# A change to a kernel

A Trainium2 kernel in raw Bass. Each change is traced through the code before it is run; then its result is given, and at the end why.

## The inputs

From the reference program:

~~~python
kernel_name = 'mk_xattn_seq_d4_seqx_r4_80d237'
~~~

The reference program's inputs, by name, type and shape:

~~~text
x: float32 [4, 512, 512]
ctx_2048: float32 [4, 512, 512]
mask_Bx1xSxS2_ff0: float32 [4, 1, 512, 512]
mask_1x1xSxS2_fc1: float32 [1, 1, 512, 512]
mask_Bx1xSxS2_ff1: float32 [4, 1, 512, 512]
L0_xattn_Wq: float32 [512, 512]
L0_xattn_bq: float32 [512]
L0_xattn_Wk: float32 [512, 128]
L0_xattn_bk: float32 [128]
L0_xattn_Wv: float32 [512, 128]
L0_xattn_bv: float32 [128]
L0_xattn_Wo: float32 [512, 512]
L0_xattn_bo: float32 [512]
L0_xattn_gamma: float32 [512]
L0_xattn_beta: float32 [512]
L1_xattn_ln1_s: float32 [512]
L1_xattn_ln1_b: float32 [512]
L1_xattn_w_qkv: float32 [512, 1536]
L1_xattn_b_qkv: float32 [1536]
L1_xattn_w_ao: float32 [512, 512]
L1_xattn_b_ao: float32 [512]
L1_xattn_ln2_s: float32 [512]
L1_xattn_ln2_b: float32 [512]
L1_xattn_w_q: float32 [512, 512]
L1_xattn_b_q: float32 [512]
L1_xattn_w_kv: float32 [512, 1024]
L1_xattn_b_kv: float32 [1024]
L1_xattn_w_co: float32 [512, 512]
L1_xattn_b_co: float32 [512]
L1_xattn_ln3_s: float32 [512]
L1_xattn_ln3_b: float32 [512]
L1_xattn_w1: float32 [512, 2048]
L1_xattn_b1: float32 [2048]
L1_xattn_w2: float32 [2048, 512]
L1_xattn_b2: float32 [512]
L2_xattn_ln1_w: float32 [512]
L2_xattn_ln1_b: float32 [512]
L2_xattn_ln2_w: float32 [512]
L2_xattn_ln2_b: float32 [512]
L2_xattn_maa_x: float32 [512]
L2_xattn_maa_w1: float32 [512, 160]
L2_xattn_maa_w2: float32 [5, 32, 512]
L2_xattn_maa_stack: float32 [1, 5, 512]
L2_xattn_time_decay: float32 [512]
L2_xattn_td_w1: float32 [512, 64]
L2_xattn_td_w2: float32 [64, 512]
L2_xattn_u: float32 [32, 16, 1]
L2_xattn_Wr: float32 [512, 512]
L2_xattn_Wk: float32 [512, 512]
L2_xattn_Wv: float32 [512, 512]
L2_xattn_Wg: float32 [512, 512]
L2_xattn_Wo: float32 [512, 512]
L2_xattn_gn_w: float32 [512]
L2_xattn_gn_b: float32 [512]
L2_xattn_ffn_maa_k: float32 [512]
L2_xattn_ffn_maa_r: float32 [512]
L2_xattn_Wfk: float32 [512, 512]
L2_xattn_Wfr: float32 [512, 512]
L2_xattn_Wfv: float32 [512, 512]
L3_xattn_ln1_w: float32 [512]
L3_xattn_ln1_b: float32 [512]
L3_xattn_ln2_w: float32 [512]
L3_xattn_ln2_b: float32 [512]
L3_xattn_maa_x: float32 [512]
L3_xattn_maa_w1: float32 [512, 160]
L3_xattn_maa_w2: float32 [5, 32, 512]
L3_xattn_maa_stack: float32 [5, 512]
L3_xattn_time_decay: float32 [512]
L3_xattn_decay_w1: float32 [512, 64]
L3_xattn_decay_w2: float32 [64, 512]
L3_xattn_faaaa: float32 [32, 16]
L3_xattn_Wr: float32 [512, 512]
L3_xattn_Wk: float32 [512, 512]
L3_xattn_Wv: float32 [512, 512]
L3_xattn_Wg: float32 [512, 512]
L3_xattn_Wo: float32 [512, 512]
L3_xattn_gn_w: float32 [512]
L3_xattn_gn_b: float32 [512]
L3_xattn_ffn_maa_k: float32 [512]
L3_xattn_ffn_maa_r: float32 [512]
L3_xattn_ffn_Wk: float32 [512, 512]
L3_xattn_ffn_Wr: float32 [512, 512]
L3_xattn_ffn_Wv: float32 [512, 512]
~~~

## The kernel

This version passes the check below. Parts that the changes do not touch are left out, as marked.

~~~python
from contextlib import ExitStack
import concourse.bass as bass
from concourse import mybir
F32 = mybir.dt.float32
F32R = mybir.dt.float32r
ALU = mybir.AluOpType
ACT = mybir.ActivationFunctionType
AX = mybir.AxisListType
P = 128
B, L, H = 4, 512, 512
C = H // P
FFN = 4
# ... lines 13 to 16 left out
LAG = 2
PSLOTS = LAG + 1
# ... lines 19 to 27 left out
BLOCKS = ['kv0', 'q0', 'o0', 'q1', 'k1', 'v1', 'o1', 'k2', 'v2', 'q2', 'o2',
# ... lines 29 to 37 left out
    def reach(self, *label):
        self.count += 1
        assert label not in self.marks, label
        self.marks[label] = self.count
        return self.sem, 1
    def when(self, *label):
        return self.sem, (self.known[label] if self.known is not None else 1)
class Ring:
    def __init__(self, known):
        self.labels, self.known = [], known
    def take(self, *label):
        self.labels.append(label)
        n = len(self.labels) - 1
        return RING0 + n % RING, self.labels[n - RING] if n >= RING else None
    def bank(self, *label):
        return RING0 + (self.known[label] if self.known is not None else 0) % RING
SIGNALS = ['tile_ready', 'scores_ready', 'context_ready', 'mlp_ready', 'vb_ready', 'reduced',
           'act_emptied', 'dve_emptied', 'exp_done', 'act_done', 'scores_taken', 'dve_done', 'inverse_done',
           'pool_done', 'normalised']
LOADS = ['x_in', 'xT_in', 'ctx_in', 'rows_in', 'mask0_in', 'mask1_in', 'mask2_in', 's0_in', 'mixers_in', 'stack0', 'stack1', 'x_stored']
def build(nc, a, known, samples=B):
    base = -(-nc.sbuf_base // 32) * 32
    top = nc.sbuf_usable_end
    def place(name, shape, offset, dt=F32):
        n = 1
        for s in shape[1:]:
            n *= s
        assert base + offset + 4 * n <= top, (name, offset + 4 * n)
        return nc.alloc_sbuf_tensor_at(name, shape, dt, offset=base + offset), offset + -(-4 * n // 32) * 32
    at = 0
    x, at = place('x', [P, C, H], at)
    ctxT, at = place('ctxT', [P, C, L], at)
    wring, at = place('wring', [P, WSLOTS, C * H], at)
    maskA, at = place('maskA', [P, C, L], at)
    maskB, at = place('maskB', [P, C, L], at)
    neg, at = place('neg', [P, C, L], at)
    khi0, _ = place('khi0', [P, L], at - 4 * C * L, F32R)
    klo0, _ = place('klo0', [P, L], at - 4 * (C - 1) * L, F32R)
    cols, at = place('cols', [P, C * len(VECTORS)], at)
    scaled, at = place('scaled', [P, 3 * C], at)
    ident, at = place('ident', [P, P], at)
    ones_block, at = place('ones_block', [P, P], at)
    permute, at = place('permute', [P, P], at)
    permute_back, at = place('permute_back', [P, P], at)
    gather, at = place('gather', [P, 4, 32], at)
    stats, at = place('stats', [P, C, 6], at)
    moments, at = place('moments', [P, C, 2], at)
    rstd, at = place('rstd', [P, C], at)
    varep, at = place('varep', [P, C], at)
    minus_half, at = place('minus_half', [P, 32], at)
    top_common = at
    rows, at = place('rows', [P, NROWS, H], at)
    srcT, at = place('srcT', [P, C, L], at)
    v1, at = place('v1', [P, C, H], at)
    v0, _ = place('v0', [P, C, 8, 32], at - 8192)
    oT, at = place('oT', [P, C, L], at)
# ... lines 94 to 100 stand in the diff
    hi, at = place('hi', [P, 4, L], at, F32R)
    lo, at = place('lo', [P, 4, L], at, F32R)
    row_max, at = place('row_max', [P, PSLOTS, C], at)
    row_sum, at = place('row_sum', [P, PSLOTS, C], at)
    row_inv, at = place('row_inv', [P, PSLOTS, C], at)
    at = top_common
    xa, at = place('xa', [P, C, L + 1], at)
    sx, at = place('sx', [P, C, L], at)
    mix, at = place('mix', [P, 4, C, L], at)
# ... lines 110 to 116 stand in the diff
    kT, at = place('kT', [P, 2, L], at)
    rT, at = place('rT', [P, 2, L], at)
    vT, at = place('vT', [P, 2, L], at)
    vhi, at = place('vhi', [P, 2, L], at, F32R)
    vlo, at = place('vlo', [P, 2, L], at, F32R)
    ruk, at = place('ruk', [P, 2, L], at)
    bonus, at = place('bonus', [P, 2, L], at)
    kvp, at = place('kvp', [P, 3, L], at)
    state, at = place('state', [P, 3, L + 1], at)
    prod, at = place('prod', [P, 3, L], at)
    recT, at = place('recT', [P, C, L], at)
    gT, at = place('gT', [P, C, L], at)
    pick, at = place('pick', [P, HS * P], at, F32R)
    mixers, at = place('mixers', [P, 2 * H], at)
    s0, at = place('s0', [P, C, HS], at)
    gsum, at = place('gsum', [P, C, 32], at)
    gsq, at = place('gsq', [P, C, 32], at)
    ginv, at = place('ginv', [P, C, 32], at)
    with ExitStack() as stack:
        ps = stack.enter_context(nc.psum_tensor('ps', [P, 8, 512], F32))
# ... lines 137 to 139 left out
        ring = Ring((known or {}).get('ring'))
        S = sig
        tile_ready, act_emptied, dve_emptied = S['tile_ready'], S['act_emptied'], S['dve_emptied']
        act_done, dve_done, pool_done = S['act_done'], S['dve_done'], S['pool_done']
        def col(name, c):
            return cols[:, COL[name] + c:COL[name] + c + 1]
        with nc.Block() as block:
            @block.sync
            def _(sp):
# ... lines 149 to 155 left out
        with nc.Block() as block:
            @block.gpsimd
            def _(pool):
                pool.memset(minus_half[:, :], -0.5).then_inc(sems['x_stored'], 16)
            @block.vector
            def _(dve):
# ... lines 162 to 168 left out
        def take(pe, *label):
            bank, before = ring.take(*label)
            if before is not None:
                evac_wait(pe, before)
            return ps[:, bank, :]
        uses = {b: n for n, b in enumerate(BLOCKS)}
        def weights(name):
            return wring[:, uses[name] % WSLOTS, :]
        def w_wait(pe, name):
            n = uses[name]
            pe.wait_ge(sems[f'w{n % WSLOTS}'], 16 * (n // WSLOTS + 1))
        loaded = [WSLOTS]
        def load_weights(sp, upto, freed):
            while loaded[0] <= uses[upto]:
                n = loaded[0]
                sp.wait_ge(*freed(BLOCKS[n - WSLOTS]))
# ... lines 185 to 189 left out
        for i in range(FFN):
            LAST[f'up_{i}'] = ('up', i, 3)
        for l in (2, 3):
# ... lines 193 to 202 stand in the diff
                    ready(fc)
                m = nc.tensor.matmul(tile, w[:, base_ + fc * H + oc * P:base_ + fc * H + (oc + 1) * P],
                                     src[:, fc, :], start=(fc == 0), stop=(fc == C - 1))
            if C - 1 in fcs:
                m.then_inc(*fin)
        def to_N(pe, tile, w, src, tc, n=H, base_=0, fin=None, ready=None):
            for fc in range(C):
                if ready is not None:
                    ready(fc)
                m = nc.tensor.matmul(tile[:, 0:n], src[:, fc, tc * P:(tc + 1) * P],
                                     w[:, fc * H + base_:fc * H + base_ + n], start=(fc == 0), stop=(fc == C - 1))
            m.then_inc(*fin)
# ... lines 215 to 218 left out
        def dve_normalise(dve, tag, tc, out):
            dve.wait_ge(*pool_done.when('rstd', tag, tc))
            nc.vector.tensor_scalar(out[:, tc, :], x[:, tc, :], moments[:, tc, 0:1], rstd[:, tc:tc + 1],
                                    ALU.subtract, ALU.mult).then_inc(*dve_done.reach('xn', tag, tc))
        def dve_norm(dve, tag, out, before, after=None):
# ... lines 224 to 231 left out
        def pool_norm(pool, tag, eps):
            for tc in range(C):
                pool.wait_ge(*dve_done.when('moments', tag, tc))
                nc.gpsimd.tensor_scalar(varep[:, tc:tc + 1], moments[:, tc, 1:2], 1.0, eps, ALU.mult, ALU.add)\
                    .then_inc(*pool_done.reach('varep', tag, tc))
                pool.wait_ge(*pool_done.when('varep', tag, tc))
                nc.gpsimd.tensor_tensor(rstd[:, tc:tc + 1], varep[:, tc:tc + 1], minus_half[:, 0:1], ALU.pow)\
                    .then_inc(*pool_done.reach('rstd', tag, tc))
        def pe_turn(pe, tag, src, what, wait, matrix=None):
            for c in range(C):
                tile = take(pe, what, tag, c)
                for t in range(C):
                    wait(pe, c, t)
                    m = nc.tensor.transpose(tile[:, t * P:(t + 1) * P], src[:, t, c * P:(c + 1) * P],
                                            (ident if matrix is None else matrix)[:, :])
                m.then_inc(*tile_ready.reach(what, tag, c))
        def pe_norm_turn(pe, tag, src):
            def wait(pe, c, t):
# ... lines 250 to 260 stand in the diff
                self.vblk, self.voff, self.qblk, self.kblk, self.koff = vblk, voff, qblk, kblk, koff
                self.src, self.oblk, self.bq, self.bk, self.scale, self.mask = src, oblk, bq, bk, scale, mask
                self.kt = 3 * hd
# ... lines 264 to 271 left out
            def parts(self, kind, g):
# ... lines 273 to 284 left out
        def pe_k(pe, A, g, fcs=range(C), tile=None, ready=None):
            label = ('k', A.tag) if A.shared else ('k', A.tag, g)
            tile = take(pe, *label) if tile is None else tile
            to_T(pe, tile, weights(A.kblk), A.src, 0 if A.shared else g, base_=A.koff, fcs=fcs, ready=ready,
                 fin=tile_ready.reach(*label) if C - 1 in fcs else None)
            return tile
        def pe_values(pe, A, tiles=range(C)):
            w_wait(pe, A.vblk)
            for tc in tiles:
                to_N(pe, take(pe, 'v', A.tag, tc), weights(A.vblk), A.src, tc, n=A.vcols, base_=A.voff,
                     fin=tile_ready.reach('v', A.tag, tc))
# ... lines 296 to 301 left out
        def pe_attention(pe, A):
# ... lines 303 to 319 left out
            for n in range(A.heads + LAG + 1):
# ... lines 321 to 324 left out
                first, final = (vg % 2 == 0, vg % 2 == 1) if A.shared else (True, True)
# ... lines 326 to 359 left out
            for tc in range(C):
                to_N(pe, take(pe, 'out', t, tc), weights(A.oblk), oT, tc, fin=tile_ready.reach('out', t, tc),
                     ready=(lambda fc: pe.wait_ge(*act_done.when('context', t, fc))) if tc == 0 else None)
# ... lines 363 to 396 left out
        def act_split(act, A, kind, g):
# ... lines 398 to 405 left out
            bias = scaled[:, t * C + g:t * C + g + 1] if kind == 'q' else col(A.bk, g)
# ... lines 407 to 413 left out
        def pool_split(pool, A, kind, g):
            t, s = A.tag, 0 if kind == 'q' else 1
            high, low = A.parts(kind, g)
# ... lines 417 to 481 left out
        def dve_attention(dve, A):
# ... lines 483 to 496 left out
            def add_max(n, qc):
                s = n % PSLOTS
                if A.shared:
                    dve.wait_ge(*S['scores_ready'].when(t, n, qc))
                    src, other, fin = ps[:, qc, :], A.mask[:, qc, :], S['scores_taken'].reach(t, n, qc)
                else:
                    dve.wait_ge(*S['scores_taken'].when(t, n, qc))
                    src, other, fin = probs[:, s, qc, :], neg[:, qc, :], dve_done.reach('sm', t, n, qc)
# ... lines 505 to 546 left out
        def pool_attention(pool, A):
# ... lines 548 to 555 left out
            for n in range(1, A.heads + 1):
# ... lines 557 to 563 left out
                for qc in range(C):
                    p = probs[:, (n - 1) % PSLOTS, qc, :]
                    nc.gpsimd.tensor_scalar(p, p, row_inv[:, (n - 1) % PSLOTS, qc:qc + 1], 1.0, ALU.mult, ALU.mult)\
                        .then_inc(*S['normalised'].reach(t, n - 1, qc))
        def pool_neg(pool, A):
# ... lines 569 to 571 left out
            ins = None
            for qc in range(C):
                ins = nc.gpsimd.tensor_scalar(neg[:, qc, :], A.mask[:, qc, :], -1.0, 10000.0, ALU.add, ALU.mult)
# ... lines 575 to 580 stand in the diff
            pe_norm_turn(pe, f'a{l}', xn2)
            w_wait(pe, f'small_{l}')
            small = weights(f'small_{l}')
            for part, (n0, rows_) in enumerate(((0, 128), (128, 32))):
                tile = take(pe, 'z', l, part)
                for fc in range(C):
                    if part == 0:
                        pe.wait_ge(*dve_done.when('xin', l, fc))
                    m = nc.tensor.matmul(tile[0:rows_, :], small[:, SMALL_MAA + fc * 160 + n0:SMALL_MAA + fc * 160 + n0 + rows_],
                                         mix[:, 0, fc, :], start=(fc == 0), stop=(fc == C - 1))
                m.then_inc(*tile_ready.reach('z', l, part))
            pe.wait_ge(sems['mixers_in'], 16 * (l - 1))
            def mixing(name, c):
                f = MIX_ROW[name]
                r, part = (32 * f, 0) if f < 4 else (0, 1)
                if c == 0:
                    pe.wait_ge(*act_emptied.when('z', l, part))
                tile = take(pe, 'mix', l, name, c)
                nc.tensor.matmul(tile, mixers[r:r + 32, part * H + c * P:part * H + (c + 1) * P], z[r:r + 32, part, :],
                                 start=True, stop=True).then_inc(*tile_ready.reach('mix', l, name, c))
            def project(hg, name, fcs=range(C), tile=None):
                if hg == 0:
                    w_wait(pe, f'{name}_{l}')
                tile = take(pe, f'{name}p', l, hg) if tile is None else tile
                to_T(pe, tile, weights(f'{name}_{l}'), mix[:, MIX_AT[name]], hg, fcs=fcs,
                     fin=tile_ready.reach(f'{name}p', l, hg) if C - 1 in fcs else None,
                     ready=(lambda fc: mix_wait(pe, l, name, fc)) if hg == 0 else None)
# ... lines 608 to 612 left out
            for fc in range(C):
                mix_wait(pe, l, 'w', fc)
# ... lines 615 to 634 left out
            def gate(c, fc, tile):
                if (c, fc) == (0, 0):
                    w_wait(pe, f'g_{l}')
                tile = take(pe, 'gp', l, c) if fc == 0 else tile
                to_T(pe, tile, weights(f'g_{l}'), mix[:, MIX_AT['g']], c, fcs=(fc,),
                     fin=tile_ready.reach('gp', l, c) if fc == C - 1 else None,
                     ready=(lambda fc: mix_wait(pe, l, 'g', fc)) if c == 0 else None)
# ... lines 642 to 657 left out
            for t in range(C * HS + lag):
                hg, j = divmod(t, HS)
                if t < C * HS:
# ... lines 661 to 667 left out
                    if hg + 1 < C and 1 <= j <= 12:
                        fc = (j - 1) % 4
# ... lines 670 to 678 left out
            def wait(pe, c, t):
                if c == 0:
                    pe.wait_ge(*act_done.when('rec', l, t))
            pe_turn(pe, l, recT, 'recN', wait, permute_back)
            def wait(pe, c, t):
# ... lines 684 to 722 stand in the diff
                    dve.wait_ge(*tile_ready.when('mix', l, name, c))
                    if name == 'k':
                        dve.wait_ge(*tile_ready.when('z', l, 1))
                    if name == 'g':
                        dve.wait_ge(*tile_ready.when('td', l))
                    nc.vector.scalar_tensor_tensor(mix[:, MIX_AT[name], c, :], ps[:, ring.bank('mix', l, name, c), :],
                                                   col(f'maa_{name}_{l}', c), sx[:, c, :], ALU.add, ALU.mult)\
                        .then_inc(*dve_emptied.reach('mix', l, name, c))
                    if c == C - 1 and name != 'g':
                        dve.wait_ge(*dve_emptied.when('mix', l, name, c))
                        m = mix[:, MIX_AT[name], c, :]
                        nc.vector.tensor_tensor(m, m, xa[:, c, 1:L + 1], ALU.add).then_inc(*dve_done.reach('mix', l, name, c))
            for name in 'wkvr':
                mixed(name)
            def heads_in(hg):
                s = hg % 2
                dve.wait_ge(*act_emptied.when('vp', l, hg))
# ... lines 740 to 745 left out
                dve.wait_ge(*act_emptied.when('rp', l, hg))
                dve.wait_ge(*act_emptied.when('kp', l, hg))
# ... lines 748 to 789 left out
            for tc in range(C):
                dve.wait_ge(*tile_ready.when('recN', l, tc))
                tile = ps[:, ring.bank('recN', l, tc), :]
                nc.vector.tensor_reduce(gsum[:, tc, :], heads(tile), AX.X, ALU.add).then_inc(*dve_done.reach('gsum', l, tc))
# ... lines 794 to 797 left out
            for tc in range(C):
                dve.wait_ge(*act_done.when('gsq', l, tc))
# ... lines 800 to 805 left out
            fin = small_step('gvar', *(dve_done.when('gsq', l, tc) for tc in range(C)))
            nc.vector.tensor_scalar(gsq[:, :, :], gsq[:, :, :], 1.0 / HS, 1e-5, ALU.mult, ALU.add).then_inc(*fin)
            fin = small_step('root_inverse', act_done.when('root', l))
            nc.vector.reciprocal(ginv[:, :, :], gsum[:, :, :]).then_inc(*fin)
            fin = small_step('root_other', dve_done.when('root_inverse', l))
            nc.vector.tensor_tensor(ginv[:, :, :], gsq[:, :, :], ginv[:, :, :], ALU.mult).then_inc(*fin)
            fin = small_step('root_twice', dve_done.when('root_other', l))
            nc.vector.tensor_tensor(ginv[:, :, :], ginv[:, :, :], gsum[:, :, :], ALU.add).then_inc(*fin)
            fin = small_step('ginv', dve_done.when('root_twice', l))
            nc.vector.reciprocal(ginv[:, :, :], ginv[:, :, :]).then_inc(*fin)
            dve.wait_ge(*dve_done.when('ginv', l))
# ... lines 817 to 834 stand in the diff
                nc.vector.tensor_tensor(recT[:, tc, :], ps[:, ring.bank('fv', l, tc), :], gT[:, tc, :], ALU.mult)\
                    .then_inc(*dve_emptied.reach('fv', l, tc))
                dve.wait_ge(*dve_emptied.when('fv', l, tc))
                nc.vector.tensor_tensor(x[:, tc, :], x[:, tc, :], recT[:, tc, :], ALU.add)\
# ... lines 839 to 845 left out
        def act_rwkv(act, l):
            act_norm(act, f'a{l}', xa, f'ln1_w_{l}', f'ln1_b_{l}', shift=1)
            for part, rows_ in enumerate((128, 32)):
                act.wait_ge(*tile_ready.when('z', l, part))
                nc.scalar.activation(z[0:rows_, part, :], ps[0:rows_, ring.bank('z', l, part), :], ACT.Tanh)\
                    .then_inc(*act_emptied.reach('z', l, part))
            act.wait_ge(*tile_ready.when('td', l))
            nc.scalar.activation(tdh[:, :], ps[0:64, ring.bank('td', l), :], ACT.Tanh).then_inc(*act_emptied.reach('td', l))
            for c in range(C):
                act.wait_ge(*tile_ready.when('decay', l, c))
                nc.scalar.activation(decay[:, c, :], ps[:, ring.bank('decay', l, c), :], ACT.Exp, bias=col(f'decay_{l}', c))\
                    .then_inc(*act_emptied.reach('decay', l, c))
            def heads_in(hg, names=('k', 'v', 'r')):
                s = hg % 2
                for name in names:
# ... lines 861 to 865 left out
                    nc.scalar.activation(out[:, s, :], ps[:, ring.bank(f'{name}p', l, hg), :], ACT.Copy)\
                        .then_inc(*act_emptied.reach(f'{name}p', l, hg))
            heads_in(0, 'k')
            for c in range(C):
                act.wait_ge(*act_emptied.when('decay', l, c))
                nc.scalar.activation(decay[:, c, :], decay[:, c, :], ACT.Exp, scale=-1.0).then_inc(*act_done.reach('w', l, c))
            heads_in(0, 'vr')
            act.wait_ge(sems['s0_in'], 16)
            for t in range(C * HS):
                hg, j = divmod(t, HS)
                if t >= 3:
                    act.wait_ge(*pool_done.when('prod', l, t - 3))
                nc.scalar.activation(state[:, t % 3, 0:1], s0[:, hg, j:j + 1], ACT.Copy).then_inc(*act_done.reach('s0', l, t))
                if j in (5, 9, 13) and hg + 1 < C:
                    heads_in(hg + 1, 'kvr'[j // 4 - 1])
                if j == 4 and hg > 0:
                    act.wait_ge(*S['context_ready'].when('rec', l, hg - 1))
                    nc.scalar.activation(recT[:, hg - 1, :], ps[:, OBANK, :], ACT.Copy).then_inc(*act_done.reach('rec', l, hg - 1))
                if hg == C - 1 and j % 4 == 3:
                    c = j // 4
                    act.wait_ge(*tile_ready.when('gp', l, c))
                    nc.scalar.activation(gT[:, c, :], ps[:, ring.bank('gp', l, c), :], ACT.Silu)\
# ... lines 888 to 898 stand in the diff
                    act.wait_ge(*dve_done.when('gsq', l, C - 1))
# ... lines 900 to 912 stand in the diff
                    .then_inc(*act_emptied.reach('fr', l, tc))
        def pool_rwkv(pool, l):
            def previous(tag, token):
                nc.gpsimd.tensor_copy(xa[:, :, 0:1], ctxT[:, :, token:token + 1]).then_inc(*pool_done.reach('prev', tag))
            pool_norm(pool, f'a{l}', 1e-5)
            previous(f'a{l}', 1)
            def add_xa(name, c):
                pool.wait_ge(*dve_emptied.when('mix', l, name, c))
                m = mix[:, MIX_AT[name], c, :]
                nc.gpsimd.tensor_tensor(m, m, xa[:, c, 1:L + 1], ALU.add).then_inc(*pool_done.reach('mix', l, name, c))
# ... lines 923 to 925 left out
            for t in range(C * HS):
                hg, j = divmod(t, HS)
                pool.wait_ge(*dve_done.when('scan', l, t))
                pool.wait_ge(*act_done.when('s0', l, t))
                if t >= 3:
                    pool.wait_ge(*S['reduced'].when(l, t - 3))
                nc.gpsimd.tensor_tensor(prod[:, t % 3, :], state[:, t % 3, 0:L], rT[:, hg % 2, :], ALU.mult)\
# ... lines 933 to 940 stand in the diff
                sp.sem_clear(sems[name])
            if name[0] == 'w':
                n = int(name[1])
                sp.dma_start(wring[:, n, :], a['blocks'][n]).then_inc(sems[name], 16)
                return
            src, dst = {'ctx_in': ('ctxT', ctxT), 'mask0_in': ('mask0', maskA), 'xT_in': ('xT', srcT)}[name]
            sp.dma_start(dst[:, :, :], a[src][index].rearrange('(c p) t -> p c t', p=P)).then_inc(sems[name], 16)
        with nc.Block() as block:
            @block.sync
            def _(sp):
# ... lines 951 to 953 left out
        with nc.Fori(0, samples) as b:
            with nc.Block() as block:
                @block.gpsimd
                def _(pool):
# ... lines 958 to 960 left out
            with nc.Block() as block:
                @block.tensor
                def _(pe):
# ... lines 964 to 966 left out
                    w_wait(pe, A2.kblk)
                    pe_k(pe, A2, 0)
                    pe_k(pe, A2, 1)
                    pe_values(pe, A2, (0, 1))
                    pe_norm_turn(pe, 'ln2', xn)
# ... lines 972 to 990 stand in the diff
                    up(0)
                    for i in range(1, FFN):
                        up(i)
                        down(i - 1)
                    down(FFN - 1)
# ... lines 996 to 998 left out
                def _(act):
                    act_attention(act, A0)
                    act_norm(act, 'ln1', srcT, 'ln1_s', 'ln1_b')
                    act_attention(act, A1)
                    act.wait_ge(sems['stack0'], stack_total(A1, 2))
                    act.wait_ge(sems['stack1'], stack_total(A1, 3))
                    act_split(act, A2, 'k', 0)
# ... lines 1006 to 1020 stand in the diff
                def _(dve):
                    dve_attention(dve, A0)
                    def affine(tc):
                        dve.wait_ge(*dve_done.when('xn', 'ln0', tc))
                        nc.vector.tensor_tensor(xn[:, tc, :], xn[:, tc, :], rows[:, 2, :], ALU.mult)\
                            .then_inc(*dve_done.reach('gamma', tc))
                        dve.wait_ge(*dve_done.when('gamma', tc))
                        nc.vector.tensor_tensor(x[:, tc, :], xn[:, tc, :], rows[:, 3, :], ALU.add)\
# ... lines 1029 to 1032 left out
                    for tc in range(C):
                        dve_normalise(dve, 'ln1', tc, xn)
                    dve_attention(dve, A1)
                    dve_norm(dve, 'ln2', xn, lambda tc: residual(dve, 1, tc))
# ... lines 1037 to 1042 stand in the diff
                        nc.vector.tensor_tensor(x[:, tc, :], ps[:, tc, :], x[:, tc, :], ALU.add)\
                            .then_inc(*dve_done.reach('x', 1, tc))
                        dve.wait_ge(*dve_done.when('x', 1, tc))
                    dve_norm(dve, 'a2', xn2, add_mlp)
# ... lines 1047 to 1053 left out
                def _(pool):
                    nc.gpsimd.memset(v0[:, :, :, :], 0.0).then_inc(*pool_done.reach('v0', 'clear'))
# ... lines 1056 to 1065 left out
                    pool_norm(pool, 'ln2', 1e-5)
                    pool_split(pool, A2, 'k', 0)
                    pool_split(pool, A2, 'k', 1)
# ... lines 1069 to 1077 stand in the diff
                def _(sp):
                    def load(dst, src, name):
                        sp.dma_start(dst, src).then_inc(sems[name], 16)
                    load(rows[:, 0:4, :], a['rows0'].unsqueeze(0).to_broadcast([P, 4, H]), 'rows_in')
# ... lines 1082 to 1111 left out
                    sp.wait_ge(*tile_ready.when('mix', 2, 'g', C - 1))
# ... lines 1113 to 1122 left out
                    fin = dve_done.when('x', 3, C - 1)
                    sp.wait_ge(*fin)
                    sp.dma_start(a['out'][b].rearrange('(c p) t -> p c t', p=P), x[:, :, :]).then_inc(sems['x_stored'], 16)
        with nc.Block() as block:
            @block.sync
            def _(sp):
# ... lines 1129 to 1205 left out
    for _ in range(2):
# ... lines 1207 to 1212 left out
~~~

## The check

Each version is built for the chip and then run in the instruction-level simulator with its race detector on. The run must end, and the outputs must be finite and agree with the reference within bounds. A version can fail by a data race, a semaphore race, a deadlock, NaN or inf, wrong values, a read of memory that it has not written, or a refusal by the build. The simulator fills memory that was never written with NaN and refuses most reads of bytes that still belong to an earlier tile.

## Change 1, to the kernel above

~~~diff
--- before.py
+++ after.py
@@ -94,7 +94,10 @@
     probs, at = place('probs', [P, PSLOTS, C, L], at)
     xn, _ = place('xn', [P, C, H], at - 4 * PSLOTS * C * L)
     pT, at = place('pT', [P, 4, C, L], at)
-    hidden, _ = place('hidden', [P, 2, C, L], at - 4 * 4 * C * L)
+    hidden, _ = place('hidden', [P, C, L], at - 4 * (4 + PSLOTS - 1) * C * L)
+    hidden_hi, _ = place('hidden_hi', [P, 2, C, L], at - 4 * 4 * C * L, F32R)
+    hidden_lo, _ = place('hidden_lo', [P, 2, C, L], at - 4 * 2 * C * L, F32R)
+    mlp_w, _ = place('mlp_w', [P, 2, 2, C * H], at, F32R)
     qstack, at = place('qstack', [96, 2, 4, L], at, F32R)
     kstack, at = place('kstack', [96, 2, 4, L], at, F32R)
     split, at = place('split', [P, 2, L], at)
@@ -110,7 +113,9 @@
     xn2, _ = place('xn2', [P, C, H], at - 16 * C * L)
     centred, _ = place('centred', [P, C, H], at - 16 * C * L)
     squared, _ = place('squared', [P, C, H], at - 12 * C * L)
-    gated, _ = place('gated', [P, C, L], at - 8 * C * L)
+    ffn_w, _ = place('ffn_w', [P, 2, 2, C * H], at, F32R)
+    act_hi, _ = place('act_hi', [P, 3, C, L], at + 4 * 4 * C * H, F32R)
+    act_lo, _ = place('act_lo', [P, 4, C, L], at - 16 * C * L, F32R)
     decay, at = place('decay', [P, C, L], at)
     z, at = place('z', [P, 2, L], at)
     tdh, at = place('tdh', [64, L], at)
@@ -193,10 +198,55 @@
             LAST |= {f'small_{l}': ('decay', l, 3), f'k_{l}': ('kp', l, 3),
                      f'r_{l}': ('rp', l, 3), f'v_{l}': ('vp', l, 3), f'g_{l}': ('gp', l, 3), f'o_{l}': ('wo', l, 3),
                      f'fk_{l}': ('fk', l, 3), f'fr_{l}': ('fr', l, 3), f'fv_{l}': ('fv', l, 3)}
-        def freed(name):
+        MLP_ORDER = [n for n in BLOCKS if n.startswith(('up', 'down'))]
+        SPLIT = {n: (mlp_w, k) for k, n in enumerate(MLP_ORDER)}
+        for l in (2, 3):
+            SPLIT |= {f'{n}_{l}': (ffn_w, k) for k, n in enumerate(('o', 'fk', 'fr', 'fv'))}
+        def used(name):
             if name.startswith('down'):
                 return S['mlp_ready'].when(name)
             return tile_ready.when(*LAST[name])
+        def freed(name):
+            return pool_done.when('wlo', name) if name in SPLIT else used(name)
+        def w_parts(name):
+            buf, k = SPLIT[name]
+            return buf[:, k % 2, 0, :], buf[:, k % 2, 1, :]
+        def act_w(act, name, *first):
+            buf, k = SPLIT[name]
+            w_wait(act, name)
+            if k >= 2:
+                order = MLP_ORDER if buf is mlp_w else [f'{n}_{name[-1]}' for n in ('o', 'fk', 'fr', 'fv')]
+                act.wait_ge(*used(order[k - 2]))
+            for w in first:
+                act.wait_ge(*w)
+            nc.scalar.activation(w_parts(name)[0], weights(name), ACT.Copy).then_inc(*act_done.reach('whi', name))
+        def pool_w(pool, name):
+            pool.wait_ge(*act_done.when('whi', name))
+            high, low = w_parts(name)
+            nc.gpsimd.tensor_tensor(low, weights(name), high.bitcast(F32), ALU.subtract).then_inc(*pool_done.reach('wlo', name))
+        def parts_wait(pe, name):
+            pe.wait_ge(*act_done.when('whi', name))
+            pe.wait_ge(*pool_done.when('wlo', name))
+        def three(w, src):
+            return ((w[0], src[0]), (w[1], src[0]), (w[0], src[1]))
+        def to_T3(pe, tile, name, src, oc, fin, ready=None):
+            for fc in range(C):
+                if ready is not None:
+                    ready(fc)
+                for k, (w, x_) in enumerate(three(w_parts(name), src)):
+                    m = nc.tensor.matmul(tile, w[:, fc * H + oc * P:fc * H + (oc + 1) * P], x_[:, fc, :],
+                                         start=(fc == 0 and k == 0), stop=(fc == C - 1 and k == 2))
+            m.then_inc(*fin)
+        def to_N3(pe, tile, name, src, tc, fin=None, ready=None, begins=True, ends=True):
+            for fc in range(C):
+                if ready is not None:
+                    ready(fc)
+                for k, (w, x_) in enumerate(three(w_parts(name), src)):
+                    m = nc.tensor.matmul(tile, x_[:, fc, tc * P:(tc + 1) * P], w[:, fc * H:(fc + 1) * H],
+                                         start=(begins and fc == 0 and k == 0), stop=(ends and fc == C - 1 and k == 2))
+            if fin is not None:
+                m.then_inc(*fin)
+            return m
         def to_T(pe, tile, w, src, oc, base_=0, fin=None, fcs=range(C), ready=None):
             for fc in fcs:
                 if ready is not None:
@@ -250,11 +300,14 @@
                 if c == 0:
                     pe.wait_ge(*dve_done.when('xn', tag, t))
             pe_turn(pe, tag, src, 'lnT', wait)
-        def act_norm(act, tag, out, wcol, bcol, shift=0):
+        def act_norm(act, tag, out, wcol, bcol, shift=0, parts=False):
             for c in range(C):
                 act.wait_ge(*tile_ready.when('lnT', tag, c))
                 nc.scalar.activation(out[:, c, shift:shift + L], ps[:, ring.bank('lnT', tag, c), :], ACT.Identity,
                                      bias=col(bcol, c), scale=col(wcol, c)).then_inc(*act_emptied.reach('lnT', tag, c))
+                if parts:
+                    act.wait_ge(*act_emptied.when('lnT', tag, c))
+                    nc.scalar.activation(hi[:, c, :], out[:, c, :], ACT.Copy).then_inc(*act_done.reach('srcT_hi', c))
         class Attention:
             def __init__(self, tag, hd, groups, vcols, vblk, voff, qblk, kblk, koff, src, oblk, bq, bk, scale, mask, rowbv, rowbo):
                 self.tag, self.hd, self.groups, self.vcols = tag, hd, groups, vcols
@@ -575,6 +628,7 @@
             ins.then_inc(*pool_done.reach('neg', A.tag))
         MIX_ROW = {'k': 0, 'w': 1, 'v': 2, 'r': 3, 'g': 4}
         MIX_AT = {'w': 3, 'k': 0, 'v': 1, 'r': 2, 'g': 3}
+        HI_AT = {'xk2': 0, 'xr2': 1, 'gated': 2, 'kk': 2}
         def mix_wait(eng, l, name, c):
             eng.wait_ge(*(dve_done if c == C - 1 and name != 'g' else pool_done).when('mix', l, name, c))
         def pe_rwkv(pe, l):
@@ -684,39 +738,42 @@
                 if c == 0:
                     pe.wait_ge(*dve_done.when('gn', l, t))
             pe_turn(pe, l, centred, 'gnT', wait)
-            w_wait(pe, f'o_{l}')
+            parts_wait(pe, f'o_{l}')
             for tc in range(C):
-                to_N(pe, take(pe, 'wo', l, tc), weights(f'o_{l}'), gated, tc, fin=tile_ready.reach('wo', l, tc),
-                     ready=(lambda fc: pe.wait_ge(*dve_done.when('gated', l, fc))) if tc == 0 else None)
+                to_N3(pe, take(pe, 'wo', l, tc), f'o_{l}', (act_hi[:, 2], act_lo[:, 2]), tc, tile_ready.reach('wo', l, tc),
+                      ready=(lambda fc: pe.wait_ge(*dve_done.when('gated_lo', l, fc))) if tc == 0 else None)
             pe_norm_turn(pe, f'f{l}', xn2)
-            w_wait(pe, f'fk_{l}')
+            parts_wait(pe, f'fk_{l}')
             for c in range(C):
-                to_T(pe, take(pe, 'fk', l, c), weights(f'fk_{l}'), mix[:, 1], c, fin=tile_ready.reach('fk', l, c),
-                     ready=(lambda fc: pe.wait_ge(*dve_done.when('xk2', l, fc))) if c == 0 else None)
-            w_wait(pe, f'fr_{l}')
-            for c in range(C):
-                pe.wait_ge(*dve_done.when('xr2', l, c))
+                to_T3(pe, take(pe, 'fk', l, c), f'fk_{l}', (act_hi[:, 0], act_lo[:, 1]), c, tile_ready.reach('fk', l, c),
+                      ready=(lambda fc: pe.wait_ge(*dve_done.when('xk2_lo', l, fc))) if c == 0 else None)
+            parts_wait(pe, f'fr_{l}')
             for tc in range(C):
-                to_N(pe, take(pe, 'fr', l, tc), weights(f'fr_{l}'), mix[:, 2], tc, fin=tile_ready.reach('fr', l, tc))
-            w_wait(pe, f'fv_{l}')
-            for c in range(C):
-                pe.wait_ge(*act_done.when('kk', l, c))
+                to_N3(pe, take(pe, 'fr', l, tc), f'fr_{l}', (act_hi[:, 1], act_lo[:, 2]), tc, tile_ready.reach('fr', l, tc),
+                      ready=(lambda fc: pe.wait_ge(*dve_done.when('xr2_lo', l, fc))) if tc == 0 else None)
+            parts_wait(pe, f'fv_{l}')
             for tc in range(C):
-                to_N(pe, take(pe, 'fv', l, tc), weights(f'fv_{l}'), mix[:, 3], tc, fin=tile_ready.reach('fv', l, tc))
+                to_N3(pe, take(pe, 'fv', l, tc), f'fv_{l}', (act_hi[:, 2], act_lo[:, 3]), tc, tile_ready.reach('fv', l, tc),
+                      ready=(lambda fc: pe.wait_ge(*dve_done.when('kk_lo', l, fc))) if tc == 0 else None)
         def dve_rwkv(dve, l):
-            def shift_mix(tag, mixes):
-                for c in range(C):
+            def shift_mix(tag, mixes, then=None):
+                def shift(c):
                     dve.wait_ge(*act_emptied.when('lnT', tag, c))
                     if c == 0:
                         dve.wait_ge(*pool_done.when('prev', tag))
                     nc.vector.tensor_tensor(sx[:, c, :], xa[:, c, 0:L], xa[:, c, 1:L + 1], ALU.subtract)\
                         .then_inc(*dve_done.reach('sx', tag, c))
-                for at_, name, out_label in mixes:
-                    for c in range(C):
-                        dve.wait_ge(*dve_done.when('sx', tag, c))
-                        nc.vector.scalar_tensor_tensor(mix[:, at_, c, :], sx[:, c, :], col(f'{name}_{l}', c),
-                                                       xa[:, c, 1:L + 1], ALU.mult, ALU.add)\
-                            .then_inc(*dve_done.reach(out_label, l, c))
+                for k, (at_, name, out_label) in enumerate(mixes):
+                    for c in range(C + 1):
+                        if c < C:
+                            if k == 0:
+                                shift(c)
+                                dve.wait_ge(*dve_done.when('sx', tag, c))
+                            nc.vector.scalar_tensor_tensor(mix[:, at_, c, :], sx[:, c, :], col(f'{name}_{l}', c),
+                                                           xa[:, c, 1:L + 1], ALU.mult, ALU.add)\
+                                .then_inc(*dve_done.reach(out_label, l, c))
+                        if c > 0 and then is not None:
+                            then(out_label, c - 1, at_)
             shift_mix(f'a{l}', ((0, 'maa_x', 'xin'),))
             def mixed(name, chunks=range(C)):
                 for c in chunks:
@@ -817,18 +874,28 @@
             for tc in range(C):
                 nc.vector.scalar_tensor_tensor(heads(centred[:, tc, :]), heads(centred[:, tc, :]), 2.0, wide(ginv[:, tc, :]),
                                                ALU.mult, ALU.mult).then_inc(*dve_done.reach('gn', l, tc))
-            for c in range(C):
-                dve.wait_ge(*act_emptied.when('gnT', l, c))
-                dve.wait_ge(*act_emptied.when('gp', l, c))
-                nc.vector.tensor_tensor(gated[:, c, :], squared[:, c, :], gT[:, c, :], ALU.mult)\
-                    .then_inc(*dve_done.reach('gated', l, c))
+            def low_part(name, c, place_):
+                dve.wait_ge(*act_done.when(name + '_hi', l, c))
+                nc.vector.tensor_tensor(act_lo[:, place_, c, :], mix[:, place_, c, :],
+                                        act_hi[:, HI_AT[name], c, :].bitcast(F32), ALU.subtract)\
+                    .then_inc(*dve_done.reach(name + '_lo', l, c))
+            for c in range(C + 1):
+                if c < C:
+                    dve.wait_ge(*act_emptied.when('gnT', l, c))
+                    dve.wait_ge(*act_emptied.when('gp', l, c))
+                    nc.vector.tensor_tensor(mix[:, 2, c, :], squared[:, c, :], gT[:, c, :], ALU.mult)\
+                        .then_inc(*dve_done.reach('gated', l, c))
+                if c > 0:
+                    low_part('gated', c - 1, 2)
             def add_wo(tc):
                 dve.wait_ge(*tile_ready.when('wo', l, tc))
                 nc.vector.tensor_tensor(x[:, tc, :], ps[:, ring.bank('wo', l, tc), :], x[:, tc, :], ALU.add)\
                     .then_inc(*dve_emptied.reach('wo', l, tc))
                 dve.wait_ge(*dve_emptied.when('wo', l, tc))
             dve_norm(dve, f'f{l}', xn2, add_wo)
-            shift_mix(f'f{l}', ((1, 'ffn_k', 'xk2'), (2, 'ffn_r', 'xr2')))
+            shift_mix(f'f{l}', ((1, 'ffn_k', 'xk2'), (2, 'ffn_r', 'xr2')), low_part)
+            for c in range(C):
+                low_part('kk', c, 3)
             def add_ffn(tc):
                 dve.wait_ge(*act_emptied.when('fr', l, tc))
                 dve.wait_ge(*tile_ready.when('fv', l, tc))
@@ -888,11 +955,17 @@
                         .then_inc(*act_emptied.reach('gp', l, c))
             act.wait_ge(*S['context_ready'].when('rec', l, C - 1))
             nc.scalar.activation(recT[:, C - 1, :], ps[:, OBANK, :], ACT.Copy).then_inc(*act_done.reach('rec', l, C - 1))
+            def high_part(name, c, place_, ready):
+                act.wait_ge(*ready)
+                nc.scalar.activation(act_hi[:, HI_AT[name], c, :], mix[:, place_, c, :], ACT.Copy)\
+                    .then_inc(*act_done.reach(name + '_hi', l, c))
+            act_w(act, f'o_{l}')
             for tc in range(C):
                 act.wait_ge(*dve_emptied.when('recN', l, tc))
                 nc.scalar.activation(squared[:, tc, :], centred[:, tc, :], ACT.Square).then_inc(*act_done.reach('gsq', l, tc))
             act.wait_ge(*dve_done.when('gvar', l))
             nc.scalar.activation(gsum[:, :, :], gsq[:, :, :], ACT.Sqrt).then_inc(*act_done.reach('root', l))
+            act_w(act, f'fk_{l}')
             for c in range(C):
                 act.wait_ge(*tile_ready.when('gnT', l, c))
                 if c == 0:
@@ -900,13 +973,22 @@
                 nc.scalar.activation(squared[:, c, :], ps[:, ring.bank('gnT', l, c), :], ACT.Identity,
                                      bias=col(f'gn_b_{l}', c), scale=col(f'gn_w_{l}', c))\
                     .then_inc(*act_emptied.reach('gnT', l, c))
+            for c in range(C):
+                high_part('gated', c, 2, dve_done.when('gated', l, c))
             act_norm(act, f'f{l}', xa, f'ln2_w_{l}', f'ln2_b_{l}', shift=1)
+            for c in range(C):
+                high_part('xk2', c, 1, dve_done.when('xk2', l, c))
+            act_w(act, f'fr_{l}')
+            for c in range(C):
+                high_part('xr2', c, 2, dve_done.when('xr2', l, c))
             for c in range(C):
                 act.wait_ge(*tile_ready.when('fk', l, c))
                 nc.scalar.activation(mix[:, 3, c, :], ps[:, ring.bank('fk', l, c), :], ACT.Relu)\
                     .then_inc(*act_emptied.reach('fk', l, c))
                 act.wait_ge(*act_emptied.when('fk', l, c))
                 nc.scalar.activation(mix[:, 3, c, :], mix[:, 3, c, :], ACT.Square).then_inc(*act_done.reach('kk', l, c))
+                high_part('kk', c, 3, act_done.when('kk', l, c))
+            act_w(act, f'fv_{l}')
             for tc in range(C):
                 act.wait_ge(*tile_ready.when('fr', l, tc))
                 nc.scalar.activation(gT[:, tc, :], ps[:, ring.bank('fr', l, tc), :], ACT.Sigmoid)\
@@ -933,8 +1015,12 @@
                     .then_inc(*pool_done.reach('prod', l, t))
                 if hg == 0 and j >= 12:
                     add_xa('g', j - 12)
+            pool_w(pool, f'o_{l}')
+            pool_w(pool, f'fk_{l}')
             pool_norm(pool, f'f{l}', 1e-5)
             previous(f'f{l}', 0)
+            pool_w(pool, f'fr_{l}')
+            pool_w(pool, f'fv_{l}')
         AHEAD = ['ctx_in', 'mask0_in', 'xT_in'] + [f'w{n}' for n in range(WSLOTS)]
         def ahead(sp, name, index, clear=True):
             if clear:
@@ -972,19 +1058,16 @@
                     pe_attention(pe, A2)
                     pe_norm_turn(pe, 'ln3', xn)
                     def up(i):
-                        w_wait(pe, f'up_{i}')
+                        parts_wait(pe, f'up_{i}')
                         for c in range(C):
-                            to_T(pe, take(pe, 'up', i, c), weights(f'up_{i}'), srcT, c, fin=tile_ready.reach('up', i, c),
-                                 ready=(lambda fc: pe.wait_ge(*act_emptied.when('lnT', 'ln3', fc))) if (i, c) == (0, 0) else None)
+                            to_T3(pe, take(pe, 'up', i, c), f'up_{i}', (hi, lo), c, tile_ready.reach('up', i, c),
+                                  ready=(lambda fc: pe.wait_ge(*dve_done.when('srcT_lo', fc))) if (i, c) == (0, 0) else None)
                     def down(i):
-                        w_wait(pe, f'down_{i}')
-                        for c in range(C):
-                            pe.wait_ge(*act_emptied.when('up', i, c))
+                        parts_wait(pe, f'down_{i}')
+                        src = hidden_hi[:, i % 2], hidden_lo[:, i % 2]
                         for tc in range(C):
-                            for fc in range(C):
-                                m = nc.tensor.matmul(ps[:, tc, :], hidden[:, i % 2, fc, tc * P:(tc + 1) * P],
-                                                     weights(f'down_{i}')[:, fc * H:(fc + 1) * H],
-                                                     start=(i == 0 and fc == 0), stop=(i == FFN - 1 and fc == C - 1))
+                            m = to_N3(pe, ps[:, tc, :], f'down_{i}', src, tc, begins=(i == 0), ends=(i == FFN - 1),
+                                      ready=(lambda fc: pe.wait_ge(*dve_done.when('hidden_lo', i, fc))) if tc == 0 else None)
                             if i == FFN - 1 and tc < C - 1:
                                 m.then_inc(*S['mlp_ready'].reach('tile', tc))
                         m.then_inc(*S['mlp_ready'].reach(f'down_{i}'))
@@ -1006,15 +1089,26 @@
                     act_split(act, A2, 'k', 1)
                     act_norm(act, 'ln2', srcT, 'ln2_s', 'ln2_b')
                     act_attention(act, A2)
-                    act_norm(act, 'ln3', srcT, 'ln3_s', 'ln3_b')
-                    for i in range(FFN):
-                        for c in range(C):
-                            act.wait_ge(*tile_ready.when('up', i, c))
-                            if i >= 2:
-                                act.wait_ge(*S['mlp_ready'].when(f'down_{i - 2}'))
-                            nc.scalar.activation(hidden[:, i % 2, c, :], ps[:, ring.bank('up', i, c), :],
-                                                 ACT.Gelu_apprx_tanh, bias=col(f'b1_{i}', c))\
-                                .then_inc(*act_emptied.reach('up', i, c))
+                    act_w(act, 'up_0', S['scores_ready'].when(2, 15, C - 1))
+                    act_norm(act, 'ln3', srcT, 'ln3_s', 'ln3_b', parts=True)
+                    act_w(act, 'up_1')
+                    for k, name in enumerate(MLP_ORDER):
+                        if name.startswith('up'):
+                            i = int(name[-1])
+                            for c in range(C):
+                                act.wait_ge(*tile_ready.when('up', i, c))
+                                if i >= 1:
+                                    act.wait_ge(*dve_done.when('hidden_lo', i - 1, c))
+                                nc.scalar.activation(hidden[:, c, :], ps[:, ring.bank('up', i, c), :],
+                                                     ACT.Gelu_apprx_tanh, bias=col(f'b1_{i}', c))\
+                                    .then_inc(*act_emptied.reach('up', i, c))
+                                act.wait_ge(*act_emptied.when('up', i, c))
+                                if i >= 2:
+                                    act.wait_ge(*S['mlp_ready'].when(f'down_{i - 2}'))
+                                nc.scalar.activation(hidden_hi[:, i % 2, c, :], hidden[:, c, :], ACT.Copy)\
+                                    .then_inc(*act_done.reach('hidden_hi', i, c))
+                        if k + 2 < len(MLP_ORDER):
+                            act_w(act, MLP_ORDER[k + 2])
                     for l in (2, 3):
                         act_rwkv(act, l)
                 @block.vector
@@ -1037,6 +1131,16 @@
                     dve_values(dve, A2, range(C))
                     dve_attention(dve, A2)
                     dve_norm(dve, 'ln3', xn, lambda tc: residual(dve, 2, tc))
+                    for c in range(C):
+                        dve.wait_ge(*act_done.when('srcT_hi', c))
+                        nc.vector.tensor_tensor(lo[:, c, :], srcT[:, c, :], hi[:, c, :].bitcast(F32), ALU.subtract)\
+                            .then_inc(*dve_done.reach('srcT_lo', c))
+                    for i in range(FFN):
+                        for c in range(C):
+                            dve.wait_ge(*act_done.when('hidden_hi', i, c))
+                            nc.vector.tensor_tensor(hidden_lo[:, i % 2, c, :], hidden[:, c, :],
+                                                    hidden_hi[:, i % 2, c, :].bitcast(F32), ALU.subtract)\
+                                .then_inc(*dve_done.reach('hidden_lo', i, c))
                     def add_mlp(tc):
                         dve.wait_ge(*(S['mlp_ready'].when('tile', tc) if tc < C - 1 else S['mlp_ready'].when(f'down_{FFN - 1}')))
                         dve.wait_ge(*pool_done.when('biased', 'mlp', tc))
@@ -1069,9 +1173,13 @@
                     pool_neg(pool, A2)
                     pool_bias(pool, 2, A2.rowbo, lambda e, tc: e.wait_ge(*dve_done.when('xn', 'ln2', tc)))
                     pool_attention(pool, A2)
+                    pool_w(pool, 'up_0')
                     pool_norm(pool, 'ln3', 1e-5)
                     pool.wait_ge(sems['rows_in'], 48)
+                    pool_w(pool, 'up_1')
                     pool_bias(pool, 'mlp', 0, lambda e, tc: e.wait_ge(*dve_done.when('xn', 'ln3', tc)))
+                    for name in MLP_ORDER[2:]:
+                        pool_w(pool, name)
                     for l in (2, 3):
                         pool_rwkv(pool, l)
                 @block.sync
~~~

### Trace

1. Hunks, in order.
   - `hidden` shrinks and moves. `hidden_hi`, `hidden_lo` and `mlp_w` are placed over pT and the stacks.
   - `gated` is removed. `ffn_w`, `act_hi` and `act_lo` alias the recurrent area.
   - `freed` now means `wlo` for 16 blocks. New helpers include `act_w`, `pool_w`, `parts_wait`, `to_T3` and `to_N3`.
   - `act_norm` gains `parts`, writing `hi`. `HI_AT` is added.
   - The `pe_rwkv` tail uses three products. `shift_mix` is interleaved. `low_part`, `high_part` and the weight splits enter the DVE, ACT and Pool streams.
   - MLP `up`/`down`, the ACT gelu loop, the DVE low parts and the Pool `pool_w` calls change.

2. Attention layout, bytes per partition. C*L*4 = 8192. Let E be the end of pT. pT is [E-32768, E) and probs is [E-57344, E-32768). `hidden` starts at E-4*6*2048 = E-49152, which is probs slot 1; `xn` is slot 0, so they are disjoint. `hidden_hi` fills [E-32768, E-16384) and `hidden_lo` the rest. `mlp_w` is 2*2*2048*4 = 32768 bytes at E. `qstack` and `kstack` are 16384 each, so it ends where `split` starts. No top grows.

3. Recurrent layout from D, the start of `decay`: decay 8192, z to 12288, tdh to 14336, kT to 18432, rT to 22528, vT to 26624, vhi to 30720, vlo to 34816, ruk to 38912, bonus to 43008, kvp to 49152, state to 55328, prod to 61472, then recT. `ffn_w` is [0, 32768) and `act_hi` [32768, 57344), short of recT and gT, which stay live. `act_lo` starts at D-32768, exactly on `mix`, so `act_lo[:, k]` is `mix[:, k]`.

4. Does the in-place low part destroy data still wanted? `low_part` waits for `name_hi`; ACT's high copy waited for the value. Places: gated 2, xk2 1, xr2 2, kk 3. PE reads (hi 2, lo 2), (hi 0, lo 1), (hi 1, lo 2), (hi 2, lo 3), which match `HI_AT`. The xr2 write into mix[2] follows `add_wo`, whose last wait is wo tile 3, so PE has finished with gated_lo. The kk write into hi 2 follows a fk tile, after every wo matmul on PE. Both reuses close.

5. Is `mlp_w` slot 0 written while PE still reads `qstack`? `act_w(act, 'up_0', S['scores_ready'].when(2, 15, C - 1))` waits for the last score tile. With 96 = 3*32 rows, A2 has 16 heads, so 15 is last. PE matmuls complete in order, as the Trainium skill's tensor engine page states, so up_0 is safe. up_1 into `kstack` follows on the same ACT stream.

6. MLP by hand. PE runs up0, up1, down0, up2, down1, up3, down2, down3; the weight ring's own use order implies BLOCKS lists them so, though its line is left out. Slots run 0,1,0,1,0,1,0,1. ACT: gelu 0, split down_0 after up_0's last tile; gelu 1, split up_2 after up_1; split down_1 after down_0; gelu 2, split up_3 after up_2; split down_2 after down_1; gelu 3, split down_3 after up_3. down_0 needs `hidden_lo` 0 and its parts, both issued before ACT waits for `down_0`. No wait points backwards.

7. Single `hidden`: gelu (i,c) waits for `hidden_lo` (i-1,c), which follows the high copy of i-1. For i=2, `hidden_hi` waits for `down_0`; DVE's `hidden_lo` 2 waits for that copy and inherits the order. At i=0 `hidden` lands on old probs, after up tile (0,0), which follows A2 on PE. The removed per-chunk waits in `down` are replaced by `hidden_lo`, four of them at tc=0.

8. Pool stream. `pool_w('up_0')` precedes `pool_norm(ln3)`; it needs only ACT's up_0 split, which depends on A2. `pool_w('up_1')` needs ACT past norm ln3, which needs rstd, already issued. Both directions close. The weaker `freed` still covers the slot bytes: ACT reads, then Pool reads, and PE no longer touches those wring slots.

9. Recurrent splits. `act_w(o)` writes [0,16384): decay, z, tdh and slot 0 of kT up to its half. It follows `context_ready` rec 3, which follows every prod, hence every scan. Does slot 1 of the weights collide with rT, vT or vhi? fk is written after `gvar`, later still. fr waits for wo 3 and fv for fk 3. Layer 3's z, decay and head copies wait on PE tiles after fv of layer 2. The bonus reads sit in left-out lines, but `act_hi` is first written after gated.

10. `shift_mix`: for k=0, c=0 it shifts, waits sx 0, mixes; c=1 mixes, then lowers chunk 0; c=4 lowers chunk 3. ACT order is xk2 highs, fr split (needs wo), xr2 highs, then fk tiles. DVE order is xk2 with lows, xr2 with lows, kk lows. No cycle. With `then=None` the fifth trip is empty.

11. Operand legality. High parts are written as F32R by ACT, low parts as F32R by DVE or Pool, and PE receives F32R on both sides. Pool touches SBUF only. Accumulation starts once and stops once per group: for `down`, start at i=0, fc=0, k=0 and stop at i=3, fc=3, k=2.

12. `hi` and `lo` now stay live through up_3. They lie at top_common + R*2048 + 118784 to 135168 (R rows), and `pick` and `mixers` occupy about 127040 to 139328 of the recurrent layout, overlapping them for small R. Could SP's first `mixers` load, unchanged here, land on live `lo`? Its wait stands in left-out lines; the later one is on `('mix', 2, 'g', C-1)`. The ordering remains open.

13. `hi` first rewrite: ACT's norm ln3 copy follows the up_0 split, after all scores, hence after the stack DMAs that read `hi`. `lo` inherits this through `srcT_hi`.

14. Weighed: every printed access is ordered. The riskiest visible new access is `mlp_w` over the stacks, closed by the `scores_ready` (2, 15, 3) wait. What remains is a possible race on `hi`/`lo` against a hidden load, which no printed line establishes. The forecast is a pass, with a data race as the likeliest alternative.

Verdict before the run: it passes the check (chance of passing: 66 in 100).

### Result

The version failed with a data race.

~~~text
RaceCondition: Single-core race (core 0)
WRITE(mix_91) without proper synchronization with prior op READ(xn2_92) which is PE instruction #2153, but this WRITE is only synchronized with PE instructions through #2152.
Prior Instruction I-3602 :  PE Matmult wait:S[act_emptied]>=240 out=[dt.float32@ps_set+2048:[[4096, 128], [1, 128]]] in=[dt.float32@ident_59_set:[[128, 128], [1, 128]], dt.float32@xn2_92_set+128:[[2048, 128], [1, 128]]] start_tensor_calc=True stop_tensor_calc=True is_transpose=True tile_size=(128, 128) tile_position=(0, 0) 
Current Instruction I-8817 : DVE TensorScalarPtr wait:S[dve_done]>=222 out=[dt.float32@mix_91_set:[[8192, 128], [1, 512]]] in=[dt.float32@sx_90_set:[[2048, 128], [1, 512]], dt.float32@cols_57_set+80:[[192, 128], [1, 1]], dt.float32@xa_89_set+1:[[2052, 128], [1, 512]]] op0=AluOpType.mult reverse0=False op1=AluOpType.add reverse1=False apply_transpose=False is_tensor_scalar_addr=False is_scalar_tensor_tensor=True is_tensor_tensor_scan=False negate_second_output=False  update:S[dve_done]++1
~~~

## Trying a fix

The DVE `scalar_tensor_tensor` waits only for `dve_done>=222` and writes `mix` at offset 0: `xin`, chunk 0. The earlier PE transpose reads `xn2` at 128, so t=0 and c=1. `xn2` is placed 16*C*L bytes before the end of `mix`, exactly on `mix[:, 0]`, and `pe_turn` reads `xn2[:, 0, :]` again for every c. The old `shift_mix` shifted all four chunks first, so `act_emptied` for `('lnT', tag, 3)` preceded any mix. The change runs `shift(c)` and the mix together: chunk 0 is written after `lnT` 0 alone, covering PE #2152 but not #2153. The repair tried here puts the whole turn before the first write to place 0. Both layers share that call; the `f` calls write places 1 and 2, off `xn2`, so their interleaving can stay.

~~~diff
--- before.py
+++ after.py
@@ -770,4 +770,6 @@
                                 shift(c)
                                 dve.wait_ge(*dve_done.when('sx', tag, c))
+                                if at_ == 0 and c == 0:
+                                    dve.wait_ge(*tile_ready.when('lnT', tag, C - 1))
                             nc.vector.scalar_tensor_tensor(mix[:, at_, c, :], sx[:, c, :], col(f'{name}_{l}', c),
                                                            xa[:, c, 1:L + 1], ALU.mult, ALU.add)\
~~~

`tile_ready` for `('lnT', tag, 3)` comes from the turn's last transpose, and PE matmuls complete in order, so every read of `xn2` precedes the first `xin` write. PE and ACT finish that turn without any result of `shift_mix`, so no cycle arises, and no count or placement changes. The MLP part ran without a report. The recurrent tail, with its `ffn_w` and `act_hi` aliases and left-out readers, had not been reached in full and may hide another race. Chance of passing: 71 in 100.

The patched version passed the check.

The run confirms that the wait for the last transpose removes the race, and no second fault showed in the recurrent tail; the patched version was not run on a chip. This is a cure: each of the four tiles reads its own part of `xn2[:, 0]`, the last of them tile 3, and the first `xin` write covers all of those bytes, so the order is needed. It gives up only the overlap of the first `xin` writes and shifts 1 and 2 with that turn. The `f` calls keep theirs.

## Why change 1 failed

Two names placed on the same bytes are one piece of memory, and a write by one engine needs a wait that covers the last read by another. The Trainium skill's overview calls unsynced access by independent engines a real hazard, so a chip could transpose overwritten data (not run). Before the change no wait named this pair: the separate shift loop's waits on ACT's emptied tiles protected it, since each tile is emptied after its transposes.

The trace in hindsight. Step 10 is where the race was missed. It traced "for k=0, c=0 it shifts, waits sx 0, mixes" and tested only for a cycle. It never asked what the old separate shift loop had waited for, nor what lay under `mix[:, 0]`. Step 3 placed `act_lo` "exactly on `mix`" but passed over `xn2`, whose offset `at - 16 * C * L` is printed nearby.

Step 14's "every printed access is ordered" is therefore false. Step 9 is also loose: `act_w` for `o` writes only [0, 8192), which is `decay`, and `pool_w` writes [8192, 16384), which covers z, tdh and all of slot 0 of `kT`.

The race left open in step 12, on `hi`/`lo` against a hidden load, is not what was reported. The patched version keeps the printed lines concerned and passed the check.

To carry over. When two loops are merged, list the waits that the first loop completed before the second began. Then check each read and each write that now comes earlier against every tensor placed on the same bytes, here a transpose source read in part by every output tile.
